# Zeroing of the aggregation's PSUM accumulators, split between the end of the maxima phase and the start of the aggregation phase

A Trainium2 kernel in raw Bass, reviewed for correctness before it was run.

## The reference

~~~python
import numpy as np
import jax
import jax.numpy as jnp
def _softmax(x, axis=-1):
    return jax.nn.softmax(x, axis=axis)
def _gelu(x):
    return jax.nn.gelu(x, approximate=True)
def _silu(x):
    return jax.nn.silu(x)
def _sigmoid(x):
    return jax.nn.sigmoid(x)
def _layernorm(x, axis=-1, eps=1e-05):
    m = jnp.mean(x, axis=axis, keepdims=True)
    v = jnp.var(x, axis=axis, keepdims=True)
    return (x - m) / jnp.sqrt(v + eps)
def _scatter_add(tgt, idx, src, axis=0):
    return tgt.at[idx].add(src)
def _segment_sum(src, seg, n):
    return jax.ops.segment_sum(src, seg, n)
kernel_name = 'mk_gps_d1_gnn_r8_85d112'
def setup_inputs(seed: int=0):
    np.random.seed(seed)
    _w = jnp.asarray
    def _rec_inputs():
        import jax
        import jax.numpy as jnp
        _gk = jax.random.key(seed)
        x = -0.0003019 + 1 * jax.random.normal(jax.random.fold_in(_gk, 1), (1250, 1024), jnp.float32)
        src = jax.random.randint(jax.random.fold_in(_gk, 2), (40000,), 0, 1250, jnp.int32)
        dst = jax.random.randint(jax.random.fold_in(_gk, 3), (40000,), 0, 1250, jnp.int32)
        _o = jnp.argsort(dst, stable=True)
        src = src[_o]
        dst = dst[_o]
        return (x, src, dst)
    x, src, dst = _rec_inputs()
    def _L0_gnn_setup():
        import jax, jax.numpy as jnp
        import numpy as np
        N = 2500
        E = 40000
        IN = 1024
        HID = 256
        H = 4
        D = HID // H
        OUT = 1024
        EPS = 1e-06
        NEG_SLOPE = 0.2
        key = jax.random.key(seed)
        ks = jax.random.split(key, 8)
        x = jax.random.normal(ks[0], (N, IN), dtype=jnp.float32)
        edge_index = jax.random.randint(ks[1], (2, E), 0, N, dtype=jnp.int64)
        s = 0.02
        return {'x': x, 'edge_index': edge_index, 'rms_w': jnp.ones((IN,), dtype=jnp.float32), 'W_down': jax.random.normal(ks[2], (IN, HID), dtype=jnp.float32) * s, 'Wl': jax.random.normal(ks[3], (HID, HID), dtype=jnp.float32) * s, 'Wr': jax.random.normal(ks[4], (HID, HID), dtype=jnp.float32) * s, 'att': jax.random.normal(ks[5], (H, D), dtype=jnp.float32) * s, 'W_up': jax.random.normal(ks[6], (HID, OUT), dtype=jnp.float32) * s}
    _L0_gnn_all = _L0_gnn_setup()
    _L0_gnn_in = {k: v for k, v in _L0_gnn_all.items() if k in ('rms_w', 'W_down', 'Wl', 'Wr', 'att', 'W_up')}
    del _L0_gnn_all
    def _L0_mix_setup():
        import jax, jax.numpy as jnp
        import numpy as np
        B, S, DM, H = (4, 512, 1024, 16)
        HD = DM // H
        def _phi(t):
            return jax.nn.elu(t) + 1.0
        key = jax.random.key(seed)
        ks = jax.random.split(key, 6)
        sc = 1.0 / np.sqrt(DM)
        return {'x': jax.random.normal(ks[0], (B, S, DM), dtype=jnp.float32), 'Wq': jax.random.normal(ks[1], (DM, DM), dtype=jnp.float32) * sc, 'bq': jnp.zeros((DM,), dtype=jnp.float32), 'Wk': jax.random.normal(ks[2], (DM, DM), dtype=jnp.float32) * sc, 'bk': jnp.zeros((DM,), dtype=jnp.float32), 'Wv': jax.random.normal(ks[3], (DM, DM), dtype=jnp.float32) * sc, 'bv': jnp.zeros((DM,), dtype=jnp.float32), 'Wo': jax.random.normal(ks[4], (DM, DM), dtype=jnp.float32) * sc, 'bo': jnp.zeros((DM,), dtype=jnp.float32)}
    _L0_mix_all = _L0_mix_setup()
    _L0_mix_in = {k: v for k, v in _L0_mix_all.items() if k in ('Wq', 'bq', 'Wk', 'bk', 'Wv', 'bv', 'Wo', 'bo')}
    del _L0_mix_all
    def _L0_ffn_setup():
        import jax, jax.numpy as jnp
        import numpy as np
        FP4_MAX = 6.0
        FP8_MAX = 448.0
        BLOCK = 16
        _FP4_VALS = jnp.array([0.0, 0.5, 1.0, 1.5, 2.0, 3.0, 4.0, 6.0], dtype=jnp.float32)
        _FP4_MIDS = jnp.array([0.25, 0.75, 1.25, 1.75, 2.5, 3.5, 5.0], dtype=jnp.float32)
        def fp4_global_scale(w):
            return FP8_MAX * FP4_MAX / jnp.max(jnp.abs(w))
        def fake_quant_nvfp4(x, global_scale):
            sh = x.shape
            xb = x.reshape(sh[:-1] + (sh[-1] // BLOCK, BLOCK))
            amax = jnp.max(jnp.abs(xb), axis=-1, keepdims=True)
            sc = jnp.clip(amax / FP4_MAX * global_scale, 0.0, FP8_MAX)
            sc8 = sc.astype(jnp.float8_e4m3fn).astype(jnp.float32)
            dq = sc8 / global_scale
            safe_dq = jnp.where(dq == 0.0, 1.0, dq)
            a = jnp.clip(jnp.abs(xb) / safe_dq, 0.0, FP4_MAX)
            q = jnp.sign(xb) * _FP4_VALS[jnp.digitize(a, _FP4_MIDS)]
            return (q * dq).reshape(sh)
        def nvfp4_linear(x, w, s_in):
            s_w = fp4_global_scale(w)
            xq = fake_quant_nvfp4(x, s_in)
            wq = fake_quant_nvfp4(w, s_w)
            return jnp.einsum('bsh,oh->bso', xq, wq)
        key = jax.random.key(seed)
        ks = jax.random.split(key, 6)
        B, S, H, I = (4, 256, 1024, 512)
        x = jax.random.normal(ks[0], (B, S, H), dtype=jnp.float32)
        gate_w = 0.05 * jax.random.normal(ks[1], (I, H), dtype=jnp.float32)
        up_w = 0.05 * jax.random.normal(ks[2], (I, H), dtype=jnp.float32)
        down_w = 0.05 * jax.random.normal(ks[3], (H, I), dtype=jnp.float32)
        s_in = (FP8_MAX * FP4_MAX / jnp.max(jnp.abs(jax.random.normal(ks[4], (1, H), dtype=jnp.float32)))).reshape(1)
        s_in_down = (FP8_MAX * FP4_MAX / jnp.max(jnp.abs(jax.random.normal(ks[5], (1, I), dtype=jnp.float32)))).reshape(1)
        return {'x': x, 'gate_w': gate_w, 'up_w': up_w, 'down_w': down_w, 's_in': s_in, 's_in_down': s_in_down}
    _L0_ffn_all = _L0_ffn_setup()
    _L0_ffn_in = {k: v for k, v in _L0_ffn_all.items() if k in ('gate_w', 'up_w', 'down_w', 's_in', 's_in_down')}
    del _L0_ffn_all
    return {'x': x, 'src': src, 'dst': dst, 'L0_gnn_rms_w': _L0_gnn_in['rms_w'], 'L0_gnn_W_down': _L0_gnn_in['W_down'], 'L0_gnn_Wl': _L0_gnn_in['Wl'], 'L0_gnn_Wr': _L0_gnn_in['Wr'], 'L0_gnn_att': _L0_gnn_in['att'], 'L0_gnn_W_up': _L0_gnn_in['W_up'], 'L0_mix_Wq': _L0_mix_in['Wq'], 'L0_mix_bq': _L0_mix_in['bq'], 'L0_mix_Wk': _L0_mix_in['Wk'], 'L0_mix_bk': _L0_mix_in['bk'], 'L0_mix_Wv': _L0_mix_in['Wv'], 'L0_mix_bv': _L0_mix_in['bv'], 'L0_mix_Wo': _L0_mix_in['Wo'], 'L0_mix_bo': _L0_mix_in['bo'], 'L0_ffn_gate_w': _L0_ffn_in['gate_w'], 'L0_ffn_up_w': _L0_ffn_in['up_w'], 'L0_ffn_down_w': _L0_ffn_in['down_w'], 'L0_ffn_s_in': _L0_ffn_in['s_in'], 'L0_ffn_s_in_down': _L0_ffn_in['s_in_down']}
def reference(x, src, dst, L0_gnn_rms_w, L0_gnn_W_down, L0_gnn_Wl, L0_gnn_Wr, L0_gnn_att, L0_gnn_W_up, L0_mix_Wq, L0_mix_bq, L0_mix_Wk, L0_mix_bk, L0_mix_Wv, L0_mix_bv, L0_mix_Wo, L0_mix_bo, L0_ffn_gate_w, L0_ffn_up_w, L0_ffn_down_w, L0_ffn_s_in, L0_ffn_s_in_down):
    import jax
    import jax.numpy as jnp
    def _L0_gnn_ref(x, edge_index, rms_w, W_down, Wl, Wr, att, W_up):
        import jax, jax.numpy as jnp
        import numpy as np
        N = 2500
        E = 40000
        IN = 1024
        HID = 256
        H = 4
        D = HID // H
        OUT = 1024
        EPS = 1e-06
        NEG_SLOPE = 0.2
        n = x.shape[0]
        ms = jnp.mean(jnp.square(x), axis=-1, keepdims=True)
        x = x * jax.lax.rsqrt(ms + EPS) * rms_w
        x = x @ W_down
        loop = jnp.arange(n, dtype=edge_index.dtype)
        src = jnp.concatenate([edge_index[0], loop])
        dst = jnp.concatenate([edge_index[1], loop])
        xl = (x @ Wl).reshape(n, H, D)
        xr = (x @ Wr).reshape(n, H, D)
        msg = xl[src] + xr[dst]
        act = jnp.where(msg > 0, msg, NEG_SLOPE * msg)
        e = jnp.einsum('ehd,hd->eh', act, att)
        m = jax.ops.segment_max(e, dst, num_segments=n)
        p = jnp.exp(e - m[dst])
        denom = jax.ops.segment_sum(p, dst, num_segments=n)
        alpha = p / (denom[dst] + 1e-16)
        out = jax.ops.segment_sum(alpha[..., None] * xl[src], dst, num_segments=n)
        out = out.reshape(n, HID)
        return out @ W_up
    def _L0_mix_ref(x, Wq, bq, Wk, bk, Wv, bv, Wo, bo):
        import jax, jax.numpy as jnp
        import numpy as np
        B, S, DM, H = (4, 512, 1024, 16)
        HD = DM // H
        def _phi(t):
            return jax.nn.elu(t) + 1.0
        b, s, dm = x.shape
        q = (x @ Wq + bq).reshape(b, s, H, HD)
        k = (x @ Wk + bk).reshape(b, s, H, HD)
        v = (x @ Wv + bv).reshape(b, s, H, HD)
        kv = jnp.einsum('bshd,bshe->bhde', _phi(k), v)
        attn = jnp.einsum('bshd,bhde->bshe', _phi(q), kv)
        attn = attn.reshape(b, s, dm)
        return attn @ Wo + bo
    def _L0_ffn_ref(x, gate_w, up_w, down_w, s_in, s_in_down):
        import jax, jax.numpy as jnp
        import numpy as np
        FP4_MAX = 6.0
        FP8_MAX = 448.0
        BLOCK = 16
        _FP4_VALS = jnp.array([0.0, 0.5, 1.0, 1.5, 2.0, 3.0, 4.0, 6.0], dtype=jnp.float32)
        _FP4_MIDS = jnp.array([0.25, 0.75, 1.25, 1.75, 2.5, 3.5, 5.0], dtype=jnp.float32)
        def fp4_global_scale(w):
            return FP8_MAX * FP4_MAX / jnp.max(jnp.abs(w))
        def fake_quant_nvfp4(x, global_scale):
            sh = x.shape
            xb = x.reshape(sh[:-1] + (sh[-1] // BLOCK, BLOCK))
            amax = jnp.max(jnp.abs(xb), axis=-1, keepdims=True)
            sc = jnp.clip(amax / FP4_MAX * global_scale, 0.0, FP8_MAX)
            sc8 = sc.astype(jnp.float8_e4m3fn).astype(jnp.float32)
            dq = sc8 / global_scale
            safe_dq = jnp.where(dq == 0.0, 1.0, dq)
            a = jnp.clip(jnp.abs(xb) / safe_dq, 0.0, FP4_MAX)
            q = jnp.sign(xb) * _FP4_VALS[jnp.digitize(a, _FP4_MIDS)]
            return (q * dq).reshape(sh)
        def nvfp4_linear(x, w, s_in):
            s_w = fp4_global_scale(w)
            xq = fake_quant_nvfp4(x, s_in)
            wq = fake_quant_nvfp4(w, s_w)
            return jnp.einsum('bsh,oh->bso', xq, wq)
        gate_out = nvfp4_linear(x, gate_w, s_in[0])
        up_out = nvfp4_linear(x, up_w, s_in[0])
        hidden = jax.nn.silu(gate_out) * up_out
        return nvfp4_linear(hidden, down_w, s_in_down[0])
    edge_index = jnp.stack([src, dst])
    xn = _layernorm(x, axis=-1)
    x = x + _L0_gnn_ref(xn, edge_index, L0_gnn_rms_w, L0_gnn_W_down, L0_gnn_Wl, L0_gnn_Wr, L0_gnn_att, L0_gnn_W_up) + _L0_mix_ref(xn[None], L0_mix_Wq, L0_mix_bq, L0_mix_Wk, L0_mix_bk, L0_mix_Wv, L0_mix_bv, L0_mix_Wo, L0_mix_bo)[0]
    x = x + _L0_ffn_ref(_layernorm(x, axis=-1)[None], L0_ffn_gate_w, L0_ffn_up_w, L0_ffn_down_w, L0_ffn_s_in, L0_ffn_s_in_down)[0]
    return x
_drawn_inputs = setup_inputs
def setup_inputs(seed=0):
    import zlib
    import numpy as np
    out = dict(_drawn_inputs(seed))
    spreads = {'L0_gnn_rms_w': (1.0, 0.6),
     'L0_mix_bq': (0.0, 0.8),
     'L0_mix_bk': (0.0, 0.8),
     'L0_mix_bv': (0.0, 0.1),
     'L0_mix_bo': (0.0, 2.0)}
    factors = {'L0_gnn_W_down': 64.0,
     'L0_gnn_Wl': 64.0,
     'L0_gnn_Wr': 64.0,
     'L0_gnn_att': 64.0,
     'L0_gnn_W_up': 64.0,
     'L0_ffn_gate_w': 64.0,
     'L0_ffn_up_w': 64.0,
     'L0_ffn_down_w': 64.0}
    for name, (base, spread) in spreads.items():
        noise = np.random.default_rng([zlib.crc32(name.encode()), seed]).standard_normal(out[name].shape)
        drawn = base * np.exp(spread * noise) if base else spread * noise
        out[name] = jnp.asarray(drawn.astype(out[name].dtype))
    for name, factor in factors.items():
        out[name] = (out[name] * factor).astype(out[name].dtype)
    return out
~~~

## The kernel before

This version passed the check below.

Parts that the change does not touch are left out, as marked.

~~~python
from contextlib import ExitStack
import concourse.bass as bass
from concourse import mybir
ALU = mybir.AluOpType
ACT = mybir.ActivationFunctionType
AX = mybir.AxisListType
F32 = mybir.dt.float32
I32 = mybir.dt.int32
BF16 = mybir.dt.bfloat16
I16 = mybir.dt.int16
F32R = mybir.dt.float32r
ds = bass.ds
N, D = 1250, 1024
E = 40000
HID, HEADS = 256, 4
DH = HID // HEADS
FF = 512
P = 128
KC = D // P
C = 125
NC = N // C
EC = E // C
TE = 128
NT = -(-E // TE)
ROWS = NT + 3
GP = 4
NPAIR = -(-(NT + NC - 1) // GP) * GP
NG = NPAIR // GP
PB = 3
XW = HID + HEADS
PANELS = D // P
TILES = [(0, 418), (418, 416), (834, 416)]
SLOTS = 5
AGG_SLOTS = 6
LB = 2
ROWS_SPLIT = slice(0, 112), slice(112, C)
PERJ = 10
NJ = (NG - 1) // PERJ
BIG = 1.0e30
PAD_DST = 4000.0
EXPM = 0x7F800000
SLOPE = 0.2
EXTW = 18
BIASED = 8
EARLY = [4, 3, 3, 3, 3, 2, 2] + [0] * (NC - 7)
WB = 512 // 16
# ... lines 47 to 67 left out
def allocate(nc, ctx):
    k = Tensors()
    def sb(name, shape, dt=F32):
        return ctx.enter_context(nc.sbuf_tensor(name, shape, dt))
    def at(tensor, size):
        return nc.sbuf_base - size
    k.src_list = nc.dram_tensor("src_list", (ROWS, TE), I32, kind="Internal").ap()
    k.dst_list = nc.dram_tensor("dst_list", (ROWS, TE), I32, kind="Internal").ap()
    k.xl_rows = nc.dram_tensor("xl_rows", (N, XW), F32, kind="Internal").ap()
    k.local_rows = nc.dram_tensor("local_rows", (PB * P, TE), BF16, kind="Internal").ap()
    k.chunk_list = nc.dram_tensor("chunk_list", (PB, P), I32, kind="Internal").ap()
    k.edge_rows = nc.dram_tensor("edge_rows", (NG, P, GP * XW), F32, kind="Internal").ap()
    k.phi_rows = nc.dram_tensor("phi_rows", (PANELS, P, N), F32, kind="Internal").ap()
    k.xb_rows = nc.dram_tensor("xb_rows", (N, D), F32, kind="Internal").ap()
    k.s_scat = ctx.enter_context(nc.semaphore("s_scat"))
    k.s_rows = ctx.enter_context(nc.semaphore("s_rows"))
    k.s_loc = [ctx.enter_context(nc.semaphore(f"s_loc{i}")) for i in range(2)]
    k.s_raw = [ctx.enter_context(nc.semaphore(f"s_raw{i}")) for i in range(2)]
    k.s_gath = [ctx.enter_context(nc.semaphore(f"s_gath{i}")) for i in range(SLOTS)]
    k.s_xb = ctx.enter_context(nc.semaphore("s_xb"))
    k.s_next = ctx.enter_context(nc.semaphore("s_next"))
    k.s_xbo = ctx.enter_context(nc.semaphore("s_xbo"))
    k.s_own_in = ctx.enter_context(nc.semaphore("s_own_in"))
    k.s_part = ctx.enter_context(nc.semaphore("s_part"))
    k.s_fin = ctx.enter_context(nc.semaphore("s_fin"))
    k.s_phi = [ctx.enter_context(nc.semaphore(f"s_phi{i}")) for i in range(2)]
    k.s_xin = [ctx.enter_context(nc.semaphore(f"s_xin{i}")) for i in range(2)]
# ... lines 95 to 137 left out
def allocate_late(nc, ctx, k):
    k.s_load = [ctx.enter_context(nc.semaphore(f"s_load{i}")) for i in range(AGG_SLOTS)]
    k.agg_gath = ctx.enter_context(nc.sbuf_tensor("agg_gath", [P, AGG_SLOTS, GP, XW], F32))
    k.prob = ctx.enter_context(nc.sbuf_tensor("prob", [P, PB * P, HEADS], F32))
    k.node_iota = ctx.enter_context(nc.sbuf_tensor("node_iota", [P, C], F32))
    k.zeros = ctx.enter_context(nc.sbuf_tensor("zeros", [1, 512], BF16))
def allocate_last(nc, ctx, k):
    k.ps_all = ctx.enter_context(nc.psum_tensor("ps_all", [P, 8, 512], F32))
    k.w_up = ctx.enter_context(nc.sbuf_tensor("w_up", [P, 2, D], F32))
    k.fs = ctx.enter_context(nc.sbuf_tensor("fs", [P, 8], F32))
    k.phi_c = ctx.enter_context(nc.sbuf_tensor("phi_c", [P, 2, KC, C], F32))
    k.x_bo = ctx.enter_context(nc.sbuf_tensor("x_bo", [C, 2, D], F32))
PANEL_ITEMS = [(j, role) for j in range(PANELS) for role in range(3)]
PANEL_NAMES = "L0_mix_Wk", "L0_mix_Wv", "L0_mix_Wq"
# ... lines 152 to 162 left out
def prepare(nc, a, k):
# ... lines 164 to 167 left out
    with ExitStack() as ctx:
        def S(name, shape, dt=F32):
            return ctx.enter_context(nc.sbuf_tensor(name, shape, dt))
        def ps(name, shape, dt=F32, ctx=ctx):
            return ctx.enter_context(nc.psum_tensor(name, shape, dt))
        def sem(name, ctx=ctx):
            return ctx.enter_context(nc.semaphore(name))
        XB, BATCHES = 7, [(0, 2), (2, 5), (5, NC)]
# ... lines 176 to 237 left out
        PAD = 32
# ... lines 239 to 260 left out
        s_x = [sem(f"s_x{c}", ctx) for c in range(NC)]
        s_const = sem("s_const", ctx)
        s_list = sem("s_list", ctx)
        s_pad = sem("s_pad", ctx)
# ... lines 265 to 305 left out
        with nc.Block() as block:
            @block.sync
            def _(sp):
# ... lines 309 to 338 left out
                sp.wait_ge(s_tile, 2)
                sp.dma_start(chunk_list.rearrange("b p -> p b"), chunk_i[:, :], allow_slow_non_contiguous=True).then_inc(s_crow, 16)
                sp.wait_ge(s_crow, 16)
                sp.dma_start(chunk_row[:, :], chunk_list.rearrange("(a b) p -> a (b p)", a=1)[:, 0:NPAIR]).then_inc(s_crow, 16)
# ... lines 343 to 358 left out
            def _(pool):
# ... lines 360 to 364 left out
                g.do(nc.gpsimd.affine_select(out=ident[:, :], in_=ident[:, :], compare_op=ALU.not_equal, fill=1.0,
                                             base=0, pattern=[[-1, P]], channel_multiplier=1))
                nc.gpsimd.tensor_copy(ident_b[:, :], ident[:, :]).then_inc(s_const, 1)
                nc.gpsimd.iota(pair_iota[:, :], pattern=[[P, PB]], base=0, channel_multiplier=1,
                               allow_small_or_imprecise_dtypes=True).then_inc(s_const, 1)
                nc.gpsimd.iota(part_iota[:, :], pattern=[[1, 1]], base=0, channel_multiplier=-1,
                               allow_small_or_imprecise_dtypes=True).then_inc(s_const, 1)
                nc.gpsimd.iota(nine[:, :], pattern=[[1, NC - 1]], base=1, channel_multiplier=0,
                               allow_small_or_imprecise_dtypes=True).then_inc(s_const, 1)
                nc.gpsimd.memset(kv[:, :, :], 0.0).then_inc(s_const, 1)
                g = Steps(pool, s_now)
                pool.wait_ge(s_flag, 1)
                with pool.If(pool.value_load(o.unsorted[0:1, 0:1]) > 0):
                    nc.gpsimd.iota(o.node_row, pattern=[[1, N]], base=0, channel_multiplier=0,
                                   allow_small_or_imprecise_dtypes=True).then_inc(s_ocon, 1)
                    nc.gpsimd.memset(o.before[:, :], 1.0).then_inc(s_ocon, 1)
                    pool.wait_ge(s_ocon, 3)
# ... lines 382 to 410 left out
            def _(pe):
                pe.wait_ge(s_ocon, 1)
                pe.wait_ge(s_bad, 1)
                pe.matmul(ps_c[:, 0:1], ones[0:C, :], o.bad[:, :], start=True, stop=True).then_inc(s_sum, 1)
                pe.wait_ge(s_flag, 1)
                with pe.If(pe.value_load(o.unsorted[0:1, 0:1]) > 0):
                    pe.wait_ge(s_ocon, 4)
                    pe.wait_ge(s_hist, 1)
                    for bank, lhs in enumerate((o.before, ones)):
                        for i, (lo, width) in enumerate(TILES):
                            m = pe.matmul(o_ps[bank][i][:, 0:width], lhs[0:C, 0:C], o.count[:, lo:lo + width], start=True, stop=True)
                    m.then_inc(s_base, 1)
                pe.wait_ge(s_const, 5)
                pe.wait_ge(s_col_in, 64)
                pe.transpose(ps_lr[:, 0:4 * KC], columns[:, :], ident[0:4 * KC, 0:4 * KC]).then_inc(s_col, 1)
                pe.wait_ge(s_sorted, 1)
                def chunk_counts():
                    pe.wait_ge(s_cnt, 1)
                    pe.matmul(ps_c[:, 0:NC - 1], ones[0:C, :], counts[:, :], start=True, stop=True).then_inc(s_cntp, 1)
                def transposes(c):
                    pe.wait_ge(s_norm, c + 1)
# ... lines 432 to 437 left out
                def down(c):
# ... lines 439 to 447 left out
                    for kk in range(KC):
                        nodes = slice(C * c, C * c + C)
                        pe.matmul(ps_down[c % 2][0:C, 0:HID], x_hi[:, kk, nodes], wd_hi[:, kk, :], start=(kk == 0), stop=False)
                        pe.matmul(ps_down[c % 2][0:C, 0:HID], x_lo[:, kk, nodes], wd_hi[:, kk, :], start=False, stop=False)
                        t = pe.matmul(ps_down[c % 2][0:C, 0:HID], x_hi[:, kk, nodes], wd_lo[:, kk, :],
                                      start=False, stop=(kk == KC - 1))
                    t.then_inc(s_down, 1)
                def xd_transposes(c):
# ... lines 456 to 565 left out
            def _(v):
# ... lines 567 to 690 left out
                v.wait_ge(s_cntp, 1)
                v.wait_ge(s_const, 5)
                q.do(v.tensor_scalar(bounds[:, 0, :], ps_c[:, 0:NC - 1], 1.0 / TE, 63.5 / TE, ALU.mult, ALU.subtract))
                q.do(v.tensor_scalar(bounds[:, 1, :], bounds[:, 0, :], 12582912.0, 12582912.0, ALU.add, ALU.subtract))
# ... lines 695 to 734 left out
def score(nc, a, k):
# ... lines 736 to 739 left out
    BATCH = [(0, 4), (4, 4), (8, 2)]
    ROLE_K, ROLE_V, ROLE_Q = 0, 1, 2
    ITEMS = PANEL_ITEMS
    NI, NTILE = len(ITEMS), 3 * len(ITEMS)
    GU = NG - 2
    UNITS = [KC * NTILE * g // GU for g in range(GU)] + [KC * NTILE] * 3
    GS = 5
    def group_of(unit):
        return max(g for g in range(GU) if UNITS[g] <= unit)
    DONE = [group_of(KC * t + KC - 1) for t in range(NTILE)]
    FIRST = [group_of(KC * t) for t in range(NTILE)]
    LOW_AT = [0, 1] + [FIRST[3 * (i - 1)] + 1 for i in range(2, NI)]
    tiles_of = lambda role: [t for t in range(NTILE) if ITEMS[t // 3][1] == role]
    K_TILES, V_TILES, Q_TILES = (tiles_of(r) for r in (ROLE_K, ROLE_V, ROLE_Q))
    E_TILES = sorted(K_TILES + Q_TILES)
    K_ROWS_AT = [DONE[3 * ITEMS.index((j, ROLE_K)) + 2] + 3 for j in range(PANELS)]
    V_ROWS_AT = [DONE[3 * ITEMS.index((j, ROLE_V)) + 2] + 2 for j in range(PANELS)]
    T_PLAN = []
# ... lines 758 to 765 left out
    LAST_G = max(g for g, *_ in T_PLAN) + 2
    with ExitStack() as ctx:
        def sb(name, shape, dt=F32):
            return ctx.enter_context(nc.sbuf_tensor("score_" + name, shape, dt))
        def ps(name, shape):
            return ctx.enter_context(nc.psum_tensor("score_" + name, shape, F32))
        def sem(name):
            return ctx.enter_context(nc.semaphore("score_" + name))
# ... lines 774 to 813 left out
        with nc.Block() as block:
# ... lines 815 to 874 left out
            def _(pe):
# ... lines 876 to 892 left out
                def panel_units(first, last):
                    for m in range(first, last):
# ... lines 895 to 901 left out
                        acc, cols = ps_m[:, t % 3, 0:width], slice(lo, lo + width)
                        pe.matmul(acc, w_hi[:, i % 2, kk, :], x_hi[:, kk, cols], start=(kk == 0), stop=False)
                        pe.matmul(acc, w_hi[:, i % 2, kk, :], x_lo[:, kk, cols], start=False, stop=False)
                        mm = pe.matmul(acc, w_lo[:, i % 2, kk, :], x_hi[:, kk, cols], start=False, stop=(kk == KC - 1))
                        if kk == KC - 1:
                            mm.then_inc(s_mix, 1)
# ... lines 908 to 1012 left out
            def _(v):
# ... lines 1014 to 1039 left out
                def peak(n):
                    v.wait_ge(s_wt, 16 * (n + 1))
                    v.tensor_reduce(k.w_amax[:, n % 3, n // 3 * WB:(n // 3 + 1) * WB], w_tile[:, :].rearrange("p (b i) -> p b i", i=16),
                                    AX.X, ALU.max, apply_absolute_value=True).then_inc(s_wm, 1)
                def seams():
                    v.wait_ge(k.s_next, 34)
# ... lines 1046 to 1077 left out
def maxima(nc, a, k):
    key = k.key_t
    with ExitStack() as ctx:
        def sb(name, shape, dt=F32):
            return ctx.enter_context(nc.sbuf_tensor("max_" + name, shape, dt))
        def ps(name, shape):
            return ctx.enter_context(nc.psum_tensor("max_" + name, shape, F32))
        def sem(name):
            return ctx.enter_context(nc.semaphore("max_" + name))
        W = HEADS * TE
        R = PB * P
        NM, FILL = 2 * PANELS, (7, 9, 12)
        WO = 4
# ... lines 1091 to 1110 left out
        ps_a = ps("ps_a", [P, PB, W])
        ps_r = ps("ps_r", [P, 3, 512])
        row_of = lambda i: ps_r[0:HEADS, :, :].rearrange("p a b -> p (a b)")[:, i * R:(i + 1) * R]
        ps_l = ps_a[:, 0, 0:2 * PB * HEADS].rearrange("p (a b h) -> p a b h", a=2, b=PB)
        ps_w = ps("ps_w", [P, 2, 512])
        s_wo = [sem(f"s_wo{i}") for i in range(WO)]
        s_mix = sem("s_mix")
        s_out = sem("s_out")
        s_const = sem("s_const")
        s_wrow = sem("s_wrow")
        s_wcol = sem("s_wcol")
# ... lines 1122 to 1129 left out
        s_edge = sem("s_edge")
        s_top = sem("s_top")
        s_ends_t = sem("s_ends_t")
        s_on = sem("s_on")
        s_on_t = sem("s_on_t")
        s_back = sem("s_back")
        s_carried = sem("s_carried")
        s_m = sem("s_m")
        s_m_t = sem("s_m_t")
        s_last = sem("s_last")
        s_last_t = sem("s_last_t")
        s_last_c = sem("s_last_c")
        s_on0 = sem("s_on0")
        s_diff = sem("s_diff")
        s_prob = sem("s_prob")
        s_exp = sem("s_exp")
        s_v = sem("s_v")
        s_p = sem("s_p")
        flat = lambda t: t.rearrange("p a b -> p (a b)")
        top4 = top[:, :].rearrange("p (b h e) -> p b h e", b=PB, h=HEADS)
        with nc.Block() as block:
            @block.sync
            def _(sp):
                for j in range(PANELS):
                    if j >= WO:
                        sp.wait_ge(s_mix, 2 * (j - WO) + 2)
                    sp.dma_start(wo[:, j % WO, :], wo_dram[j, :, :]).then_inc(s_wo[j % WO], 16)
                for g in range(AGG_SLOTS):
                    edge_load(sp, k, g)
            @block.gpsimd
            def _(pool):
                q = Steps(pool, s_p)
                nc.gpsimd.iota(k.node_iota[:, :], pattern=[[1, C]], base=0, channel_multiplier=0,
                               allow_small_or_imprecise_dtypes=True).then_inc(s_const, 1)
                nc.gpsimd.memset(k.zeros[:, :], 0.0).then_inc(s_const, 1)
                nc.gpsimd.memset(on[:, 0, 0:1], -BIG).then_inc(s_on0, 1)
                nc.gpsimd.memset(on[:, 1, R - 1:R], -BIG).then_inc(s_on0, 1)
                q.mark(nc.gpsimd.tensor_scalar(real[:, :, :], key[:, :, :], 0.5, None, ALU.is_gt))
                q.mark(nc.gpsimd.tensor_scalar(last_t[:, :, TE - 1], k.seam[:, 0, :], -1.0, 1.0, ALU.mult, ALU.add))
                pool.wait_ge(s_same, 1)
                q.do(nc.gpsimd.tensor_scalar(last_t[:, :, 0:TE - 1], same[:, :, :], -1.0, 1.0, ALU.mult, ALU.add))
                q.do(nc.gpsimd.tensor_tensor(last_t[:, :, :], last_t[:, :, :], real[:, :, :], ALU.mult))
                pool.sem_inc(s_last, 1)
                pool.wait_ge(s_on_t, 1)
                pool.wait_ge(s_last_c, 1)
                q.mark(nc.gpsimd.tensor_scalar(k.ext[:, :, 2 * HEADS], last[:, 0:NPAIR], 1.0, None, ALU.mult))
                q.mark(nc.gpsimd.tensor_scalar(k.ext[:, :, EXTW - 1], last[:, 0:NPAIR], 0.0, None, ALU.mult))
                q.wait()
            @block.tensor
            def _(pe):
                def mix_weights(first, last):
                    for i in range(first, last):
                        j, half = i // 2, i % 2
                        pe.wait_ge(s_wo[j % WO], 16 * (j // WO + 1))
                        if i == 0:
                            pe.wait_ge(s_wdone, 1)
                        if i >= 2:
                            pe.wait_ge(s_out, i - 1)
                        pe.matmul(ps_w[:, half, :], k.kv[:, j, :], wo[:, j % WO, half * 512:(half + 1) * 512],
                                  start=True, stop=True).then_inc(s_mix, 1)
                pe.transpose(ps_w[0:3, 0, 0:P], k.w_scale[:, 1, :], k.ident[:, :]).then_inc(s_wrow, 1)
                for b in range(PB):
                    for h in range(HEADS):
                        t = pe.transpose(ps_a[:, b, h * TE:(h + 1) * TE], k.score[:, b * P:(b + 1) * P, h], k.ident[:, :])
                t.then_inc(s_score_t, 1)
                pe.wait_ge(s_wcol, 1)
                pe.transpose(ps_w[:, 1, 0:3], w_row[:, :], k.ident[0:3, 0:3]).then_inc(s_wback, 1)
                pe.wait_ge(s_seam, 1)
                for i in range(3):
                    for b in range(PB):
                        t = pe.transpose(row_of(i)[:, b * P:(b + 1) * P], seam[:, i, b, :], k.ident[:, :])
                t.then_inc(s_seam_t, 1)
                pe.wait_ge(s_rows, 1)
                pe.wait_ge(s_last, 1)
                for b in range(PB):
                    t = pe.transpose(ps_r[:, 2, b * P:(b + 1) * P], last_t[:, b, :], k.ident[:, :])
                t.then_inc(s_last_t, 1)
                mix_weights(0, FILL[0])
                pe.wait_ge(s_top, 1)
                for i, end in ((0, TE - 1), (1, 0)):
                    for b in range(PB):
                        t = pe.transpose(row_of(i)[:, b * P:(b + 1) * P], top4[:, b, :, end], k.ident[:, :])
                t.then_inc(s_ends_t, 1)
                mix_weights(FILL[0], FILL[1])
                pe.wait_ge(s_on, 1)
                for i in range(2):
                    for b in range(PB):
                        t = pe.transpose(ps_l[:, i, b, :], on[:, i, b * P:(b + 1) * P], k.ident[0:HEADS, 0:HEADS])
                t.then_inc(s_on_t, 1)
                mix_weights(FILL[1], FILL[2])
                for b in range(PB):
                    pe.wait_ge(s_m, b + 1)
                    for h in range(HEADS):
                        t = pe.transpose(ps_a[:, b, h * TE:(h + 1) * TE], top4[:, b, h, :], k.ident[:, :])
                    t.then_inc(s_m_t, 1)
                mix_weights(FILL[2], NM)
            @block.scalar
            def _(act):
                def out_mix(first, last):
                    for i in range(first, last):
                        act.wait_ge(s_mix, i + 1)
                        act.activation(k.mix_w[:, i // 2, i % 2 * 512:(i % 2 + 1) * 512], ps_w[:, i % 2, :], ACT.Copy).then_inc(s_out, 1)
                act.wait_ge(s_same, 1)
                for b in range(PB):
                    act.activation(pen_b[:, b, :, 0:TE - 1], same[:, b, :].unsqueeze(1).to_broadcast([P, HEADS, TE - 1]),
                                   ACT.Copy, bias=-BIG, scale=BIG).then_inc(s_pen, 1)
                act.wait_ge(s_wback, 1)
                act.activation(k.w_scale[:, 0, :], ps_w[:, 1, 0:3], ACT.Copy).then_inc(s_wdone, 1)
                act.wait_ge(s_seam_t, 1)
                act.activation(pen_row[:, :, :].rearrange("p a r -> p (a r)"), ps_r[0:HEADS, :, :].rearrange("p a b -> p (a b)")[:, 0:3 * R],
                               ACT.Copy).then_inc(s_rows, 1)
                act.wait_ge(s_last_t, 1)
                act.activation(last[:, :], ps_r[:, 2, 0:R], ACT.Copy).then_inc(s_last_c, 1)
                out_mix(0, FILL[1])
                act.wait_ge(s_on_t, 1)
                act.activation(back[:, :, :, :], ps_l, ACT.Copy).then_inc(s_back, 1)
                act.wait_ge(s_back, 1)
                act.wait_ge(s_edge, 1)
                for b in range(PB):
                    for h in range(HEADS):
                        t = act.activation(carried[:, b, h, :], edge_pen[:, 1, b, :], ACT.Identity, bias=back[:, 1, b, h:h + 1])
                    t.then_inc(s_carried, 1)
                out_mix(FILL[1], FILL[2])
                act.wait_ge(s_diff, 1)
                act.activation(k.prob[:, :, :], diff, ACT.Exp).then_inc(s_prob, 1)
                act.wait_ge(s_prob, 1)
                act.activation(k.ext[:, :, 0:HEADS], k.prob[:, 0:NPAIR, :], ACT.Copy).then_inc(s_exp, 1)
                act.wait_ge(s_exp, 1)
                out_mix(FILL[2], NM)
            @block.vector
            def _(v):
                q = Steps(v, s_v)
                q.do(v.tensor_tensor(same[:, :, :], key[:, :, 1:], key[:, :, 0:TE - 1], ALU.is_equal))
                v.sem_inc(s_same, 1)
                for b in range(PB):
                    s3 = same[:, b, :].unsqueeze(1).to_broadcast([P, HEADS, TE - 1])
                    q.mark(v.tensor_scalar(pen_f[:, b, :, 1:], s3, BIG, BIG, ALU.mult, ALU.subtract))
                q.mark(v.memset(pen_f[:, :, :, 0:1], -BIG))
                q.mark(v.memset(pen_b[:, :, :, TE - 1:TE], -BIG))
                q.do(v.tensor_copy(seam[:, :, :, :], k.seam_pen[:, :, :].unsqueeze(3).to_broadcast([P, 3, PB, HEADS])))
                v.sem_inc(s_seam, 1)
                v.wait_ge(s_wrow, 1)
                q.do(v.tensor_reduce(w_col[:, :], ps_w[0:3, 0, 0:P], AX.X, ALU.max))
                q.do(v.tensor_copy(w_row[:, :], w_col[:, :].to_broadcast([3, P])))
                v.sem_inc(s_wcol, 1)
                v.wait_ge(s_score_t, 1)
                q.do(v.tensor_tensor_scan(fwd[:, :], pen_f[:, :, :, :].rearrange("p a b c -> p (a b c)"), flat(ps_a[:, :, :]),
                                          -BIG, ALU.add, ALU.max))
                v.wait_ge(s_pen, PB)
                q.do(v.tensor_tensor_scan(top[:, ::-1], pen_b[:, :, :, :].rearrange("p a b c -> p (a b c)")[:, ::-1], fwd[:, ::-1],
                                          -BIG, ALU.add, ALU.max))
                v.sem_inc(s_top, 1)
                for i, end in ((0, 0), (1, TE - 1)):
                    q.mark(v.tensor_tensor(edge_pen[:, i, :, :], key[:, :, :], key[:, :, end:end + 1].to_broadcast([P, PB, TE]),
                                           ALU.is_equal))
                q.wait()
# ... lines 1286 to 1332 left out
NEAR_ONE = 1.0 + 2.0 ** -7
COARSE = NEAR_ONE * 2.0 ** 22
# ... lines 1335 to 1362 left out
def aggregate(nc, a, k):
# ... lines 1364 to 1366 left out
    NW = 3 * NJ
    GS, OS = AGG_SLOTS, 4
    DQ = 2
    NP = NW // 2
    TURN_AT = [6 * (n // 2) + 7 + 3 * (n % 2) for n in range(NW)]
    PIECES = [(c, half) for c in range(NC) if EARLY[c] for half in range(2)]
    STEPS = [(p, kk) for p, (c, half) in enumerate(PIECES) for kk in range(EARLY[c])]
    STEP_AT = [2 + (NG - 9) * p // len(PIECES) + kk // 2 for p, kk in STEPS]
    ENDS_AT = [max(at for at, (q, kk) in zip(STEP_AT, STEPS) if q == p) for p in range(len(PIECES))]
    with ExitStack() as ctx:
        def sb(name, shape, dt=F32):
            return ctx.enter_context(nc.sbuf_tensor("agg_" + name, shape, dt))
        def sem(name):
            return ctx.enter_context(nc.semaphore("agg_" + name))
# ... lines 1381 to 1387 left out
        small = sb("small", [P, 2, NJ * WB])
        zeros, node_iota = k.zeros, k.node_iota
        w_pair = [k.score[:, :, :].rearrange("p i h -> p (i h)")[:, 0:1024], k.misc[:, :]]
        ps_o, ps_m = k.ps_all[:, 0:6, :], k.ps_all[:, 6:8, :]
        o_flat = ps_o.rearrange("p a b -> p (a b)")
        EXTRA = 5 * 512
# ... lines 1394 to 1400 left out
        s_agg = sem("s_agg")
        s_phi_o = sem("s_phi_o")
        s_step = sem("s_step")
        s_piece = sem("s_piece")
        s_dense = sem("s_dense")
        s_out = sem("s_out")
        s_wt = [sem(f"s_wt{i}") for i in range(2)]
        s_round = sem("s_round")
        s_prod = sem("s_prod")
        s_clip = sem("s_clip")
        s_size = sem("s_size")
        s_v = sem("s_v")
        with nc.Block() as block:
            @block.sync
            def _(sp):
                def load_edges(g):
                    sp.wait_ge(s_agg, g - GS + 1)
                    edge_load(sp, k, g)
                def load_phi(c):
                    sp.dma_start(k.phi_c[:, c % 2, :, :], k.phi_rows[:, :, C * c:C * c + C].rearrange("k p n -> p k n")).then_inc(k.s_phi[c % 2], 16)
                def load_pair(m):
                    if m >= 2:
                        sp.wait_ge(s_round, m - 1)
                    kind, j = m // 4, m % 4
                    sp.dma_start(w_pair[m % 2].rearrange("p (t i) -> p t i", t=2),
                                 w_rows[kind][2 * j * P:(2 * j + 2) * P, :].rearrange("(t p) i -> p t i", p=P)).then_inc(s_wt[m % 2], 16)
                load_pair(0)
                load_phi(0)
                for g in range(GS, NG):
                    load_edges(g)
                    if g == GS:
                        load_pair(1)
                    if g == GS + 4:
                        load_phi(1)
                    if g == GS + 8:
                        for c in range(2, 7):
                            sp.dma_start(phi_o[:, c - 2, :, :], k.phi_rows[0:3, :, C * c:C * c + C].rearrange("k p n -> p k n")).then_inc(s_phi_o, 16)
                    if g >= GS + 22 and (g - GS - 22) % 6 == 0 and (g - GS - 22) // 6 < 5:
                        part = slice((g - GS - 22) // 3, (g - GS - 22) // 3 + 2)
                        sp.dma_start(k.own_rows[:, part, :], k.xl_rows[C * part.start:C * part.stop, 0:HID].rearrange("(c p) f -> p c f", p=C)
                                     ).then_inc(k.s_own_in, 16)
                    for m in range(2, NP):
                        if g == 6 * m - 2:
                            load_pair(m)
                sp.dma_start(k.w_up[:, :, :], a["L0_gnn_W_up"].rearrange("(k p) o -> p k o", p=P)).then_inc(k.s_fin, 16)
                for i, name in enumerate(("L0_ffn_s_in", "L0_ffn_s_in_down")):
                    sp.dma_start(k.fs[:, i:i + 1], a[name].rearrange("(a f) -> a f", a=1).to_broadcast([P, 1])).then_inc(k.s_fin, 16)
            @block.gpsimd
            def _(pool):
                pool.wait_ge(k.s_xb, 16)
                add_bias(nc, a, k, 0)
                for p, (c, half) in enumerate(PIECES):
                    pool.wait_ge(s_piece, p + 1)
                    if half == 0:
                        pool.wait_ge(k.s_xbo, 16 * (c + 1))
                        add_bias(nc, a, k, c + 1)
                    nc.gpsimd.dma_start(k.xb_rows[C * c:C * c + C, half * 512:(half + 1) * 512], piece[:, :], accum_op=ALU.add
                                        ).then_inc(k.s_part, 16)
            @block.tensor
            def _(pe):
                for b in range(6):
                    pe.matmul(ps_o[0:C, b, :], zeros[:, 0:C], zeros[:, :], start=True, stop=False, skip_group_check=True)
                chunk_regs = [[pe.alloc_register(f"agg_chunk{i}_{q}") for q in range(GP)] for i in range(2)]
                def chunks_of(g):
                    regs = chunk_regs[g % 2]
                    pe.load(regs, k.chunk_row[0:1, g * GP:(g + 1) * GP])
                    return [pe.snap(r, min_val=0, max_val=NC - 1) for r in regs]
                def aggregate_group(g, cs):
                    pe.wait_ge(s_hot, g + 1)
                    pe.wait_ge(s_weigh, g + 1)
                    for q in range(GP):
                        lhs = hot[:, g % OS, q, :]
                        if q == DQ:
                            pe.wait_ge(s_scaled, g + 1)
                        pe.matmul(o_flat[0:C, ds(cs[q] * HID, HID)], lhs.bitcast(F32), gath[:, g % GS, q, 0:HID],
                                  start=False, stop=False, skip_group_check=True)
                        m = pe.matmul(o_flat[0:C, ds(cs[q] * EXTW + EXTRA, EXTW)], lhs,
                                      ext_flat[:, (g * GP + q) * EXTW:(g * GP + q + 1) * EXTW],
                                      start=False, stop=False, skip_group_check=True)
                    m.then_inc(s_agg, 1)
                def early_projection(i):
                    p, kk = STEPS[i]
                    c, half = PIECES[p]
                    if kk == 0:
                        if p:
                            pe.wait_ge(s_piece, p)
                        if c < 2:
                            pe.wait_ge(k.s_phi[c], 16)
                        else:
                            pe.wait_ge(s_phi_o, 80)
                    pe.matmul(ps_y, phi_of(c)[:, kk, :], k.mix_w[:, kk, half * 512:(half + 1) * 512], start=(kk == 0),
                              stop=(kk == EARLY[c] - 1)).then_inc(s_step, 1)
                def turn(n):
                    m, lo = n // 2, n % 2 * 512
                    if n:
                        pe.wait_ge(s_out, n)
                    pe.wait_ge(s_prod, m + 1)
                    for c in range(4):
                        t = pe.transpose(ps_w[:, c, :], xq[:, m % 2, lo + c * P:lo + (c + 1) * P], k.ident_b[:, :])
                    t.then_inc(s_dense, 1)
                cs = chunks_of(0)
                for g in range(NG):
                    for n in range(NW):
                        if g == TURN_AT[n]:
                            turn(n)
                    for i in range(len(STEPS)):
                        if g == STEP_AT[i]:
                            early_projection(i)
                    following = chunks_of(g + 1) if g + 1 < NG else None
                    aggregate_group(g, cs)
                    cs = following
                pe.wait_ge(s_out, NW)
                pe.wait_ge(s_piece, len(PIECES))
            @block.scalar
            def _(act):
                def scale_rows(g):
                    act.wait_ge(s_load[g % GS], 16 * (g // GS + 1))
                    for q in range(DQ, GP):
                        for h in range(HEADS):
                            part = gath[:, g % GS, q, h * DH:(h + 1) * DH]
                            t = act.activation(part, part, ACT.Copy, scale=k.prob[:, g * GP + q, h:h + 1])
# ... lines 1522 to 1597 left out
class RowQuantiser:
    def __init__(self, v, steps, amax, small, work, coarse):
        self.v, self.q, self.amax, self.small, self.work, self.coarse = v, steps, amax, small, work, coarse
    def scales(self, x, width):
# ... lines 1602 to 1605 left out
        p2 = self.small[0:C, 1, :].bitcast(BF16)[:, 0:nb]
        q.do(v.tensor_reduce(amax, x.rearrange("p (n s) -> p n s", s=16), AX.X, ALU.max, apply_absolute_value=True))
        q.do(v.tensor_scalar(t, amax, (1.0 - 2.0 ** -22) / 6.0, 448.0, ALU.mult, ALU.min))
        q.do(v.tensor_scalar(p2, t, NEAR_ONE * 2.0 ** -6, 2.0 ** 20, ALU.max, ALU.mult))
# ... lines 1610 to 1633 left out
def finish(nc, a, k, out):
    gnn_t, mix_w, ident_b, w_up, fs, phi_c, x_bo = k.gnn_t, k.mix_w, k.ident_b, k.w_up, k.fs, k.phi_c, k.x_bo
    with ExitStack() as ctx:
        def sb(name, shape, dt=F32):
            return ctx.enter_context(nc.sbuf_tensor("fin_" + name, shape, dt))
        def sem(name):
            return ctx.enter_context(nc.semaphore("fin_" + name))
# ... lines 1641 to 1713 left out
        HEAD = 4
        with nc.Block() as block:
# ... lines 1716 to 1763 left out
            def _(pe):
# ... lines 1765 to 1771 left out
                def mix_part(c, half):
                    for kk in range(EARLY[c], KC):
                        pe.matmul(ps_y[0:C, half, :], phi_c[:, c % 2, kk, :], mix_w[:, kk, half * 512:half * 512 + 512],
                                  start=(kk == EARLY[c]), stop=False)
                def gnn_part(c, half):
                    for kk in range(2):
                        m = pe.matmul(ps_y[0:C, half, :], gnn_t[:, kk, C * c:C * c + C], w_up[:, kk, half * 512:half * 512 + 512],
                                      start=False, stop=(kk == 1))
                    if half:
                        m.then_inc(s_y, 1)
# ... lines 1782 to 1836 left out
                def stay_warm(n):
                    for i in range(n):
                        pe.matmul(ps_y[0:C, 0, :], ident_b[:, 0:C], k.gate_q[:, 1, :, 0, :], start=True, stop=True)
                pe.wait_ge(s_phi[0], 16)
                for half in range(2):
# ... lines 1842 to 2104 left out
def kernel(**inputs):
    import numpy as np
    import concourse.bacc as bacc
    from concourse.bass_utils import run_bass_kernel_spmd as run
    nc = bacc.Bacc("TRN2", target_bir_lowering=False, num_devices=1)
    arrays, a = {}, {}
    for name, value in inputs.items():
        value = np.ascontiguousarray(value)
        arrays["in_" + name] = value
        a[name] = nc.dram_tensor("in_" + name, value.shape, mybir.dt.from_np(value.dtype), kind="ExternalInput").ap()
    out = nc.dram_tensor("out_0", (N, D), F32, kind="ExternalOutput").ap()
# ... lines 2116 to 2119 left out
~~~

## The change

The aggregation phase accumulates into six PSUM banks, and TensorE must first zero them with matmuls of a zero row. Three of those banks are the ones `ps_r` occupies in the maxima phase, and they are idle once the segment-end and last-flag transposes have been consumed. The change clears them there, repeating the clear around the last two weight products so that TensorE stays busy while it waits for ScalarE. The aggregation phase then opens with three clears instead of six.

~~~diff
--- before.py
+++ after.py
@@ -1186,8 +1186,11 @@
                         if i >= 2:
                             pe.wait_ge(s_out, i - 1)
                         pe.matmul(ps_w[:, half, :], k.kv[:, j, :], wo[:, j % WO, half * 512:(half + 1) * 512],
                                   start=True, stop=True).then_inc(s_mix, 1)
+                def clear_sums():
+                    for b in range(3):
+                        pe.matmul(ps_r[0:C, b, :], k.zeros[:, 0:C], k.zeros[:, :], start=True, stop=False, skip_group_check=True)
                 pe.transpose(ps_w[0:3, 0, 0:P], k.w_scale[:, 1, :], k.ident[:, :]).then_inc(s_wrow, 1)
                 for b in range(PB):
                     for h in range(HEADS):
                         t = pe.transpose(ps_a[:, b, h * TE:(h + 1) * TE], k.score[:, b * P:(b + 1) * P, h], k.ident[:, :])
@@ -1221,9 +1224,14 @@
                     pe.wait_ge(s_m, b + 1)
                     for h in range(HEADS):
                         t = pe.transpose(ps_a[:, b, h * TE:(h + 1) * TE], top4[:, b, h, :], k.ident[:, :])
                     t.then_inc(s_m_t, 1)
-                mix_weights(FILL[2], NM)
+                mix_weights(FILL[2], NM - 2)
+                pe.wait_ge(s_const, 2)
+                for i in range(3):
+                    clear_sums()
+                mix_weights(NM - 2, NM)
+                clear_sums()
             @block.scalar
             def _(act):
                 def out_mix(first, last):
                     for i in range(first, last):
@@ -1457,9 +1465,9 @@
                     nc.gpsimd.dma_start(k.xb_rows[C * c:C * c + C, half * 512:(half + 1) * 512], piece[:, :], accum_op=ALU.add
                                         ).then_inc(k.s_part, 16)
             @block.tensor
             def _(pe):
-                for b in range(6):
+                for b in range(3):
                     pe.matmul(ps_o[0:C, b, :], zeros[:, 0:C], zeros[:, :], start=True, stop=False, skip_group_check=True)
                 chunk_regs = [[pe.alloc_register(f"agg_chunk{i}_{q}") for q in range(GP)] for i in range(2)]
                 def chunks_of(g):
                     regs = chunk_regs[g % 2]
~~~

## The check

The check is the build for the chip, then a run in the instruction-level simulator with its race detector on. The run must end, and the outputs must be finite and agree with the reference within bounds. The ways it can end:

A. it passes
B. a data race: two accesses to the same memory (SBUF, PSUM or DRAM) that nothing orders, a PSUM bank conflict among them
C. a semaphore race: a wait that different increments can meet, or an increment or clear that is not ordered with a wait and can change what the wait sees
D. deadlock or hang: instructions wait on each other for ever, whether the build finds the cycle, the simulator stops, or the run times out
E. NaN or inf turns up in an output or on the way
F. wrong values: finite, but they differ from the reference by more than the check allows
G. a read of memory that was never written or still holds another tile's data, or an access out of bounds
H. the build refuses the kernel: no space, an operand or instruction that the hardware rules do not allow, or a check of the builder such as low-precision accumulation
I. the chip stops the program with an error

## The review, before the run

**Bank mapping.** This carries the whole change. In `maxima`, `ps_a` is `[P, PB, W]` with W = 4·128 = 512, which is three banks. `ps_r` is three banks and `ps_w` two, so together they fill PSUM and no outer PSUM tensor can be live. `at()` returns `nc.sbuf_base - size`, so SBUF allocation grows upward. If PSUM does the same, `ps_a` is banks 0–2, `ps_r` 3–5 and `ps_w` 6–7. `ps_all` takes all eight banks, and `ps_o = k.ps_all[:, 0:6, :]`. The aggregation clears 0–2, and 3–5 are the old `ps_r`. Ten chunks of 256 columns use banks 0–4, and `EXTRA = 5 * 512` puts the extra columns in bank 5, so all six banks are covered.

**Written bits and data.** `clear_sums` writes `ps_r[0:C, b, :]`: 125 partitions reach all four quadrants, over all 512 columns, with `start=True`. The Trainium skill's "PSUM — Partial Sum Buffer" says the bits belong to physical PSUM and change only by TensorE instructions, and that bits and data persist. After the last `clear_sums()` the shown code puts no PSUM writer on banks 3–5 before the aggregation's `start=False` matmuls. Those therefore add onto zero.

**Earlier readers of `ps_r`.**
- The `pen_row` copy: PE waits `s_rows`. Safe.
- The `last` copy reads `ps_r[:, 2, 0:R]`, and PE never waits `s_last_c`. ScalarE issues `out_mix(0, FILL[1])` after it, and PE waits `s_out` up to 12 by i = 13. ScalarE completes in order, and the passing code already relies on this: `s_carried` is incremented only on the last of four activations. Safe.
- The segment-end rows: VectorE must read them to make `on`, and PE waits `s_on` before transposing `on`. PE later waits `s_m` up to 3, which also covers VectorE work before that point. A later VectorE read would have to sit in the unshown tail. `last` is copied to SBUF, and the tail's subject is `ps_a`.
- `diff` is defined before `ps_r` is allocated. The eight lines left out among the semaphores match the eight semaphores otherwise undeclared. So `diff` cannot be a view of `ps_r`, although the element counts match.

**Bank conflicts.** During the clears VectorE may read `ps_a` (0–2) and ScalarE `ps_w` (6–7). Neither is in 3–5. Banks 0–2 are still being read here, and they remain cleared in `aggregate`.

**`k.zeros`.** Pool increments `s_const` once for `node_iota` and once for the memset, and `pe.wait_ge(s_const, 2)` needs both. Both are issued before any Pool wait, so this adds no cycle. The tensor stays allocated into `aggregate`.

**Counts.** `FILL[2]` = 12 and NM = 16, so the products are split 12–13 and 14–15. Each of the 16 still increments `s_mix` once, and `out_mix` still makes 16 `s_out` increments. At i = 14 PE needs `s_out` ≥ 13, which comes from ScalarE after `s_diff`. That depends on `s_m_t`, already issued. No deadlock. The clears carry no semaphore.

**Phase boundary.** The final clears and the first accumulating matmuls are both in-order TensorE work. Other engines read `ps_o` only after later TensorE completions.

**Shapes and builder.** K = 1, M = 125, N = 512 in bf16 is the form `aggregate` already used, with `skip_group_check=True` for the open groups. Numerics are unchanged: the accumulators start from exact zeros.

**Least trusted place.** Banks 3–5 are initialised through `max_ps_r` and accumulated through `ps_all`. A top-down PSUM allocator would leave a bank with stale values, and a simulator that tied PSUM contents to tensor names would object to the inherited zeros. Written bits kept by physical bank and the upward allocation argue against both.

A 86%, B 4%, C 1%, D 1%, E 2%, F 2%, G 3%, H 1%, I 0%

Forecast: A

## The result

The version read memory that it had not written, or went out of bounds.

~~~text
RuntimeError: Attempt to read data for psum tensor ps_all (id: 12) accessed memory that's potentially conflicting with
  - max_ps_r (line 1084, 
~~~

## The repair

A later version passed the same check. Against the failing version:

~~~diff
--- before.py
+++ after.py
@@ -1181,21 +1181,21 @@
                     for i in range(first, last):
                         j, half = i // 2, i % 2
                         pe.wait_ge(s_wo[j % WO], 16 * (j // WO + 1))
                         if i == 0:
                             pe.wait_ge(s_wdone, 1)
                         if i >= 2:
                             pe.wait_ge(s_out, i - 1)
                         pe.matmul(ps_w[:, half, :], k.kv[:, j, :], wo[:, j % WO, half * 512:(half + 1) * 512],
                                   start=True, stop=True).then_inc(s_mix, 1)
-                def clear_sums():
+                def stay_warm():
                     for b in range(3):
-                        pe.matmul(ps_r[0:C, b, :], k.zeros[:, 0:C], k.zeros[:, :], start=True, stop=False, skip_group_check=True)
+                        pe.matmul(ps_r[0:C, b, :], k.zeros[:, 0:C], k.zeros[:, :], start=True, stop=True)
                 pe.transpose(ps_w[0:3, 0, 0:P], k.w_scale[:, 1, :], k.ident[:, :]).then_inc(s_wrow, 1)
                 for b in range(PB):
                     for h in range(HEADS):
                         t = pe.transpose(ps_a[:, b, h * TE:(h + 1) * TE], k.score[:, b * P:(b + 1) * P, h], k.ident[:, :])
                 t.then_inc(s_score_t, 1)
                 pe.wait_ge(s_wcol, 1)
                 pe.transpose(ps_w[:, 1, 0:3], w_row[:, :], k.ident[0:3, 0:3]).then_inc(s_wback, 1)
                 pe.wait_ge(s_seam, 1)
                 for i in range(3):
@@ -1222,21 +1222,21 @@
                 mix_weights(FILL[1], FILL[2])
                 for b in range(PB):
                     pe.wait_ge(s_m, b + 1)
                     for h in range(HEADS):
                         t = pe.transpose(ps_a[:, b, h * TE:(h + 1) * TE], top4[:, b, h, :], k.ident[:, :])
                     t.then_inc(s_m_t, 1)
                 mix_weights(FILL[2], NM - 2)
                 pe.wait_ge(s_const, 2)
                 for i in range(3):
-                    clear_sums()
+                    stay_warm()
                 mix_weights(NM - 2, NM)
-                clear_sums()
+                stay_warm()
             @block.scalar
             def _(act):
                 def out_mix(first, last):
                     for i in range(first, last):
                         act.wait_ge(s_mix, i + 1)
                         act.activation(k.mix_w[:, i // 2, i % 2 * 512:(i % 2 + 1) * 512], ps_w[:, i % 2, :], ACT.Copy).then_inc(s_out, 1)
                 act.wait_ge(s_same, 1)
                 for b in range(PB):
                     act.activation(pen_b[:, b, :, 0:TE - 1], same[:, b, :].unsqueeze(1).to_broadcast([P, HEADS, TE - 1]),
@@ -1460,19 +1460,19 @@
                 for p, (c, half) in enumerate(PIECES):
                     pool.wait_ge(s_piece, p + 1)
                     if half == 0:
                         pool.wait_ge(k.s_xbo, 16 * (c + 1))
                         add_bias(nc, a, k, c + 1)
                     nc.gpsimd.dma_start(k.xb_rows[C * c:C * c + C, half * 512:(half + 1) * 512], piece[:, :], accum_op=ALU.add
                                         ).then_inc(k.s_part, 16)
             @block.tensor
             def _(pe):
-                for b in range(3):
+                for b in range(6):
                     pe.matmul(ps_o[0:C, b, :], zeros[:, 0:C], zeros[:, :], start=True, stop=False, skip_group_check=True)
                 chunk_regs = [[pe.alloc_register(f"agg_chunk{i}_{q}") for q in range(GP)] for i in range(2)]
                 def chunks_of(g):
                     regs = chunk_regs[g % 2]
                     pe.load(regs, k.chunk_row[0:1, g * GP:(g + 1) * GP])
                     return [pe.snap(r, min_val=0, max_val=NC - 1) for r in regs]
                 def aggregate_group(g, cs):
                     pe.wait_ge(s_hot, g + 1)
                     pe.wait_ge(s_weigh, g + 1)
~~~

## Which parts matter

Each of these was run through the same check:

- only the part of the repair at lines 1469 to 1469 (from `for b in range(3):`) of the failing version: passed the check

## Why

The fault is the line `for b in range(3):` in `aggregate`. It opens only banks 0 to 2 of `ps_o`, while the phase accumulates into banks 0 to 5. Banks 3 to 5 were left to `clear_sums()` in `maxima`, which writes through another tensor: `pe.matmul(ps_r[0:C, b, :], ...)`.

The two phases do not share a PSUM tensor. `ps_r` is made by `nc.psum_tensor("max_" + name, shape, F32)` inside the `ExitStack` of `maxima`. `ps_all` is `[P, 8, 512]` in F32, which is all eight banks, so it can exist only once the `max_` tensors are released. The zeros therefore sit in bytes last written under the name `max_ps_r`, and the aggregation meets them as `ps_all`.

After the cut, `aggregate` does no `start=True` write through `ps_o` in banks 3 to 5. Chunk c uses columns 256c to 256c+255 of `o_flat`, so chunks 6 and 7 fall in bank 3 and chunks 8 and 9 in bank 4. The extra columns start at `EXTRA = 5 * 512`, which is bank 5, so the first group already touches that bank. All of these matmuls have `start=False` and use what is there.

The simulator refuses a read of bytes that still belong to an earlier tensor. The message says this: a read "for psum tensor ps_all" met memory "potentially conflicting with" `max_ps_r`. Line 1084 is the `nc.psum_tensor` line of `maxima`, so it names an allocation and not an access.

The run of parts decides the repair. Line 1469 alone, turning `range(3)` back into `range(6)`, passed. It writes all 512 columns of banks 3 to 5 on partitions 0 to 124 through `ps_all`, with `start=True`, before any accumulation. The bytes then belong to the tensor that reads them.

The rest of the repair was not needed for the pass. The passing part kept the old `clear_sums` body with `stop=False, skip_group_check=True`, and kept all its calls. Line 1469 already makes those matmuls throwaway work; renaming them `stay_warm`, closing their groups with `stop=True` and dropping the skip only make the code say so.

Line 1469 is more than a way to quiet the check. It also frees the aggregation from needing `ps_r` to lie exactly under banks 3 to 5 of `ps_all`, which no printed line states. If it does lie there, the values were already zero, and the line only renews ownership.

Three things are open. The message names no instruction, so the refused read may be an accumulating matmul or a later copy out of PSUM. It gives no bank, and the printed text stops after the first conflicting tensor. No run shows the numbers the failing version would have produced.

## On a chip

Probably no harm if `ps_r` occupies banks 3 to 5: the Trainium skill's page on PSUM says data and written bits belong to physical banks, are shared by tensors aliasing a bank and persist, so the sums would start from zero. That placement is not shown by any printed line; with a different one the `start=False` matmuls could add onto stale values and give wrong sums without an error. Nothing was run on a chip.

## The review in hindsight

The review named the cause and priced it at 3%. Under its least trusted place it wrote that "a simulator that tied PSUM contents to tensor names would object to the inherited zeros". It then closed the suspicion with "Written bits kept by physical bank and the upward allocation argue against both."

That step was wrong for the simulator. Both arguments concern where data and bits sit on the chip. Neither says whether the simulator lets one tensor read bytes last written under another, and its rule is that bytes of an earlier tile may as a rule not be read. The review answered a question about the checker with a fact about the hardware.

With that rule, the code was enough to settle it. `ps_r` dies with the `ExitStack` of `maxima`, and `ps_all` must be allocated afterwards because it needs every bank. Listing the printed writes made through `ps_all` before its first use gives banks 0 to 2 only, while `EXTRA = 5 * 512` puts the first group's extra columns in bank 5.

The checks of ordering, counts and bank conflicts were not contradicted by the run: restoring line 1469 alone passed with the other changed lines in place.

## What to carry to other kernels

When initialisation is moved into an earlier phase, check that it is written through the same tensor that later reads or accumulates. Bytes inherited from a released tensor are refused by the simulator even where the physical bank would hold the right values. For each accumulator, list the `start=True` writes made through its own name and compare them with every bank its `start=False` matmuls reach. A skill page on how PSUM keeps its bits describes the chip and does not answer what the checker accepts.
